# Transformer decoder layer: self-attention, cross-attention and block-quantised feed-forward

A Trainium2 kernel in raw Bass, and a series of changes to it. Each change is traced through the code, then its result is given.

The kernel handles 64 batch elements as 32 units of two, and `steps` runs every engine through the same skewed pipeline, in which `t.back(k)` names the unit that a stage works on. The first seven steps are unrolled, a loop then emits four steps per trip, and a tail drains the last units; `score_side` and `value_side` fold the weights after steps 1 and 2. PE fills the four banks of `ps_s` with scores and shares the four banks of `ps_f` among 21 named fills, where `bank_free` finds the previous fill of the same bank in `FILLS` and waits for its `out` count. ACT and DVE empty the banks, Pool computes low parts, roots and residual sums, and SP moves data between HBM and SBUF. Only semaphores order the engines: `done[name]` counts fills, `out[name]` counts reads of a bank, and further semaphores guard the two-slot SBUF buffers.

## The inputs

The reference program's inputs, by name, type and shape:

~~~text
x: float32 [64, 128, 256]
ctx_1024: float32 [64, 128, 256]
mask_BxSxS2_ik1: int32 [64, 128, 128]
L0_attn_w_q: float32 [256, 256]
L0_attn_w_k: float32 [256, 64]
L0_attn_w_v: float32 [256, 64]
L0_attn_w_o: float32 [256, 256]
L0_attn_g: float32 [256]
L0_xattn_Wq: float32 [1024, 256]
L0_xattn_bq: float32 [1024]
L0_xattn_Wk: float32 [1024, 256]
L0_xattn_bk: float32 [1024]
L0_xattn_Wv: float32 [1024, 256]
L0_xattn_bv: float32 [1024]
L0_xattn_Wo: float32 [256, 1024]
L0_xattn_bo: float32 [256]
L0_ffn_weight: float32 [256, 256]
L0_ffn_bias: float32 [256]
~~~

## The kernel

This version passes the check below. Parts that the changes do not touch are left out, as marked.

~~~python
from contextlib import ExitStack
import numpy as np
import concourse.bass as bass
from concourse import mybir
F32 = mybir.dt.float32
F32R = mybir.dt.float32r
BF16 = mybir.dt.bfloat16
I32 = mybir.dt.int32
ALU = mybir.AluOpType
ACT = mybir.ActivationFunctionType
AX_X = mybir.AxisListType.X
P = 128
B, S, D = 64, 128, 256
KC = D // P
PAIR = 2
UNITS = B // PAIR
HEADS, KV, DH = 16, 4, 16
DX = 1024
XC = DX // P
GROUPS = 4
W = PAIR * D
LAGS = 6
UNROLL = 4
FIRST = 7
LAST = FIRST + (UNITS - FIRST) // UNROLL * UNROLL
LN_EPS = 1e-5
RMS_EPS = float(np.finfo(np.float32).eps)
INV_SQRT_D = 1.0 / 16.0
INV_SQRT_DX = 1.0 / 32.0
FILL = -(2.0 ** 15) / INV_SQRT_DX
BLOCK = 32
NB = D // BLOCK
FP6_MAX = 7.5
MAGIC = 1.5 * 2.0 ** 20
TIE = 2.0 ** -19
EXPONENT = 0x7F800000
C_ID, C_RQ, C_RK, C_SEL, C_END = 0, P, 2 * P, 4 * P, 12 * P
FILLS = [("q", 1, 0), ("kv", 1, 1), ("mT0", 2, 2), ("ot0", 3, 3), ("ot1", 3, 0),
         ("V", 1, 2), ("G", 4, 1), ("snT", 3, 2), ("e", 4, 3), ("trc", 3, 1), ("pv0", 2, 0),
         ("mT1", 2, 2), ("wo", 3, 3), ("trx", 0, 1), ("U", 3, 0), ("trd", 5, 2),
         ("aT", 4, 3), ("pv1", 2, 1), ("au", 4, 2), ("trx2", 3, 0), ("ffn", 5, 3)]
NAMES = [name for name, _, _ in FILLS]
BANK = {name: at for name, _, at in FILLS}
PARTED = {"snT": 0, "trd": 1, "trx2": 0, "trx": 2}
class Step:
    def __init__(self, n, mod):
        self.n, self.mod = n, mod % 4
    def back(self, k):
        return Step(self.n - k, self.mod - k)
    def live(self):
        return not isinstance(self.n, int) or 0 <= self.n < UNITS
def at_least(eng, sem, n):
    if not isinstance(n, int) or n > 0:
        eng.wait_ge(sem, n)
def steps(eng, emit, score_side=None, value_side=None):
    for t in range(FIRST):
        emit(Step(t, t))
        if t == 1 and score_side is not None:
            score_side()
        if t == 2 and value_side is not None:
            value_side()
    with eng.Fori(0, (LAST - FIRST) // UNROLL) as i:
        for j in range(UNROLL):
            emit(Step(i * UNROLL + (FIRST + j), FIRST + j))
    for t in range(LAST, UNITS + LAGS - 1):
        emit(Step(t, t))
def decoder_layer(nc, x_d, ctx_d, mask_d, wq_d, wk_d, wv_d, wo_d, g_d, Wq_d, bq_d, Wk_d, bk_d,
                  Wv_d, bv_d, Wo_d, bo_d, fw_d, fb_d, const_d, out_d):
    with ExitStack() as stack:
        def sb(name, shape, dt=F32):
            return stack.enter_context(nc.sbuf_tensor(name, [P] + shape, dt))
        def sem(name):
            return stack.enter_context(nc.semaphore(name))
# ... lines 74 to 86 left out
        M_HL = sb("M_HL", [2, KC, D], F32R)
        wdT_HL = sb("wdT_HL", [2, KC, D], F32R)
        b_cols = sb("b_cols", [3, XC])
        N = sb("N", [KC, D])
# ... lines 91 to 99 left out
        x = sb("x", [4, PAIR, D])
        cx = sb("cx", [2, PAIR, D])
        mask = sb("mask", [2, PAIR * P], I32)
        masked = sb("masked", [2, PAIR * P], I32)
        stats = sb("stats", [3, PAIR, 6])
        mv = sb("mv", [3, 2, PAIR, 2])
        var = sb("var", [3, 2, PAIR])
        rstd = sb("rstd", [3, 2, PAIR])
        xn = sb("xn", [PAIR, D])
        xnT = sb("xnT", [2, KC, PAIR * P], F32R)
        qT = sb("qT", [2, PAIR, P])
        kT = sb("kT", [2, PAIR, P])
        kvT = sb("kvT", [PAIR, P])
        qHL = sb("qHL", [2, 2, 2, PAIR, P], F32R)
        kHL = sb("kHL", [2, 2, 2, PAIR, P], F32R)
        qS = sb("qS", [2, GROUPS, 2, PAIR, P], F32R)
        kS = sb("kS", [2, 2, 2, PAIR, P], F32R)
        V = sb("V", [2, PAIR, KV, 2 * DH])
        top = sb("top", [PAIR, GROUPS, 2, 2])
        topN = sb("topN", [PAIR, 2, P], BF16)
        topT = sb("topT", [PAIR, 2, P], BF16)
        O = sb("O", [PAIR, 4 * P])
        O_rec = sb("O_rec", [PAIR, HEADS])
        s = sb("s", [PAIR, D])
        sT = sb("sT", [2, KC, PAIR, P], F32R)
# ... lines 125 to 158 left out
        U = place_b[:, 6 * W:].rearrange("p (r b n) -> p r b n", r=2, b=PAIR)
        x1, x1b, xn2, xn3 = (place_c[:, k * 2 * W:(k + 1) * 2 * W]
                             .rearrange("p (r b n) -> p r b n", r=2, b=PAIR) for k in range(4))
        ps_s = stack.enter_context(nc.psum_tensor("ps_s", [P, GROUPS, 512], F32))
        ps_f = stack.enter_context(nc.psum_tensor("ps_f", [P, 4, 512], F32))
        def bank(name):
            return ps_f[:, BANK[name], :]
# ... lines 166 to 193 left out
        e_max_done, e_bias_done = sem("e_max_done"), sem("e_bias_done")
        a_done, a_rec_done = sem("a_done"), sem("a_rec_done")
        quant = sem("quant")
        quo_done, rnd_done = sem("quo_done"), sem("rnd_done")
        xd_done = sem("xd_done")
        set_pool, set_dve = sem("set_pool"), sem("set_dve")
        set_pe, set_act = sem("set_pe"), sem("set_act")
        x_u = x_d.rearrange("(u b) s d -> u s b d", b=PAIR)
        ctx_u = ctx_d.rearrange("(u b) s d -> u s b d", b=PAIR)
        mask_u = mask_d.rearrange("(u b) s t -> u s b t", b=PAIR)
        out_u = out_d.rearrange("(u b) s d -> u s b d", b=PAIR)
        block = stack.enter_context(nc.Block())
        K_ROWS = slice(0, KV * DH)
        STACK = 24 * 16 // 2
        QUANT = 6
        SET_DVE = 19
        @block.sync
        def _(sp):
            def rows(w, c):
                return w.rearrange("(c p) n -> p c n", c=c)
            def row_everywhere(v):
                return v.rearrange("(a n) -> a n", a=1).broadcast_to([P, D])
            def load_x(t):
                at_least(sp, out["wo"], t.n - 3)
                sp.dma_start(x[:, t.mod, :, :], x_u[t.n]).then_inc(x_in[t.mod], 16)
            load_x(Step(0, 0))
# ... lines 220 to 232 left out
            sp.dma_start(y_bias[:], row_everywhere(bo_d)).then_inc(rest_in, 16)
            sp.dma_start(f_bias[:], row_everywhere(fb_d)).then_inc(rest_in, 16)
            sp.dma_start(fw[:], rows(fw_d, KC)).then_inc(rest_in, 16)
            sp.dma_start(wo[:], rows(wo_d, KC)).then_inc(rest_in, 16)
            def load(t):
                if t.live() and not (isinstance(t.n, int) and t.n < 2):
                    load_x(t)
                uc = t.back(2)
                if uc.live():
                    at_least(sp, done["trc"], uc.n - 1)
                    sp.dma_start(cx[:, uc.mod % 2, :, :], ctx_u[uc.n]).then_inc(cx_in[uc.mod % 2], 16)
                um = t.back(3)
                if um.live():
                    at_least(sp, masked_done, um.n - 1)
                    sp.dma_start(mask[:, um.mod % 2, :].rearrange("p (b t) -> p b t", b=PAIR),
                                 mask_u[um.n]).then_inc(mask_in[um.mod % 2], 16)
                uy = t.back(6)
                if uy.live():
                    at_least(sp, out["ffn"], uy.n + 1)
                    sp.dma_start(out_u[uy.n], y[:, uy.mod % 2, :, :]).then_inc(y_out[uy.mod % 2], 16)
                us = t.back(1)
                if us.live():
                    r = us.mod % 2
                    at_least(sp, s2_done[1], 4 * us.n - 4)
                    for part, ready in enumerate((high_done, low_done)):
                        sp.wait_ge(ready[0], us.n + 1)
                        for copy in range(2):
                            q_rows = slice(32 * (2 * copy + part), 32 * (2 * copy + part) + 32)
                            for g in range(GROUPS):
# ... lines 262 to 273 left out
            for r in range(2):
                sp.wait_ge(y_out[r], 16 * (UNITS // 2))
        @block.tensor
        def _(pe):
# ... lines 278 to 297 left out
                for j in range(XC):
                    last = mm(ps_s[:, 1, D:D + 1], b_wide[:, 0, j, :], b_cols[:, 0, j:j + 1],
                              start=(j == 0), stop=(j == XC - 1))
                for c in range(KC):
                    for j in range(XC):
                        last = mm(ps_s[:, 1, D + 1 + c:D + 2 + c], Wk[:, j, c * P:(c + 1) * P],
                                  b_cols[:, 0, j:j + 1], start=(j == 0), stop=(j == XC - 1))
                last.then_inc(set_pe, 1)
                pe.wait_ge(set_act, 4)
                pe.wait_ge(set_dve, 12)
            def value_side():
                pe.wait_ge(value_in, 16)
                pe.wait_ge(out["pv1"], 1)
                for c in range(KC):
                    for j in range(XC):
                        last = mm(ps_f[:, 1, c * D:(c + 1) * D], Wv[:, j, c * P:(c + 1) * P],
                                  WoT[:, j, :], start=(j == 0), stop=(j == XC - 1))
                last.then_inc(set_pe, 1)
                for j in range(XC):
                    last = mm(ps_f[:, 3, 0:D], b_wide[:, 1, j, :], WoT[:, j, :],
                              start=(j == 0), stop=(j == XC - 1))
                last.then_inc(set_pe, 1)
                pe.wait_ge(xd_done, 1)
                pe.wait_ge(set_dve, SET_DVE - 1)
                for c in range(KC):
                    for o in range(KC):
                        last = tr(ps_f[:, 3, c * D + o * P:c * D + (o + 1) * P],
                                  xd[:, o, c * P:(c + 1) * P], ident)
                last.then_inc(set_pe, 1)
                pe.wait_ge(set_dve, SET_DVE)
            pe.wait_ge(attn_in, 16 * 5)
            pe.wait_ge(set_dve, 6)
            def bank_free(t, name):
                n = NAMES.index(name)
                while True:
                    n -= 1
                    if n < 0:
                        n, t = n + len(FILLS), t.back(1)
                    if isinstance(t.n, int) and t.n < 0:
                        return
                    before, lag, at = FILLS[n]
                    if at == BANK[name] and t.back(lag).live():
                        at_least(pe, out[before], t.n - lag + 1)
                        return
            def transposes(t, lag, name, src, ready, count, dtype=F32):
                v = t.back(lag)
                if not v.live():
                    return
                at_least(pe, ready, count(v))
                bank_free(t, name)
                for c in range(KC):
                    for b in range(PAIR):
                        k = c * PAIR + b
                        last = tr(bank(name)[:, k * P:(k + 1) * P], src(v, b, c), ident)
                last.then_inc(done[name], 1)
            def products(t, lag, name, lhsT, w, waits):
                v = t.back(lag)
                if not v.live():
                    return
                for sm in waits:
                    at_least(pe, sm, v.n + 1)
                bank_free(t, name)
                for b in range(PAIR):
                    for c in range(KC):
                        last = mm(bank(name)[:, b * D:(b + 1) * D], lhsT(v, b, c), w[:, c, :],
                                  start=(c == 0), stop=(c == KC - 1))
                last.then_inc(done[name], 1)
            def product_of_parts(to, lhsT, rhs):
                terms = [(i, j, c) for c in range(KC) for i, j in ((0, 0), (0, 1), (1, 0))]
                for n, (i, j, c) in enumerate(terms):
                    last = mm(to, lhsT(i, c), rhs(j, c), start=(n == 0), stop=(n == len(terms) - 1))
                return last
            def scores_for_max(t, b):
                v = t.back(2)
                if not v.live():
                    return
                r = v.mod % 2
                if b == 0:
                    pe.wait_ge(stacked[r], STACK * (v.n - r) + 2 * STACK)
                for g in range(GROUPS):
                    if b == 0:
                        at_least(pe, exp_done[1], 4 * v.n - 3 + g)
                    else:
                        pe.wait_ge(exp_done[0], 4 * v.n + g + 1)
                    for ch in range(2):
                        last = mm(ps_s[:, g, ch * 256:(ch + 1) * 256], qS[:, r, g, ch, b, :],
                                  kS[:, r, g % 2, :, b, :], start=True, stop=True)
                    if g % 2 == 1:
                        last.then_inc(s1_done[b], 1)
            def transpose_max(t, b):
                v = t.back(2)
                if not v.live():
                    return
                name = f"mT{b}"
                pe.wait_ge(top_done[b], v.n + 1)
                bank_free(t, name)
                to = bank(name)[:, 0:P].bitcast(BF16)
                for ch in range(2):
                    last = tr(to[:, ch * P:(ch + 1) * P], topN[:, b, ch, :], ident_bf[:])
                last.then_inc(done[name], 1)
            def scores(t, b):
                v = t.back(2)
                if not v.live():
                    return
                r = v.mod % 2
                pe.wait_ge(out[f"mT{b}"], v.n + 1)
                for g in range(GROUPS):
                    for h in range(2):
                        to = ps_s[:, g, h * 256:(h + 1) * 256]
                        mm(to, kS[:, r, g % 2, h, b, :], qS[:, r, g, :, b, :], start=True, stop=False)
                        last = mm(to, sel[:, g, h, :], topT[:, b, :, :], start=False, stop=True)
                    last.then_inc(s2_done[b], 1)
# ... lines 410 to 423 left out
            def transpose_out(t, b):
                v = t.back(3)
                if not v.live():
                    return
                name = f"ot{b}"
                pe.wait_ge(out[f"pv{b}"], v.n + 1)
                bank_free(t, name)
                for k in range(4):
                    last = tr(bank(name)[:, k * P:(k + 1) * P], O[:, b, k * P:(k + 1) * P], ident)
                last.then_inc(done[name], 1)
            def step(t):
                scores_for_max(t, 0)
                v = t.back(1)
                if v.live():
                    pe.wait_ge(low["trx"], v.n + 1)
                    bank_free(t, "q")
                    for ch in range(2):
                        last = product_of_parts(bank("q")[:, ch * 256:(ch + 1) * 256],
                                                lambda i, c: wq_HL[:, i, c, ch * P:(ch + 1) * P],
                                                lambda j, c: xnT[:, j, c, :])
                    last.then_inc(done["q"], 1)
                    bank_free(t, "kv")
                    product_of_parts(bank("kv")[:, 0:256], lambda i, c: wkv_HL[:, i, c, :],
                                     lambda j, c: xnT[:, j, c, :]).then_inc(done["kv"], 1)
                transpose_max(t, 0)
                transpose_out(t, 0)
                transpose_out(t, 1)
                scores(t, 0)
                v = t.back(1)
                if v.live():
                    pe.wait_ge(v_done, v.n + 1)
                    bank_free(t, "V")
                    for b in range(PAIR):
                        last = tr(bank("V")[:, b * P:(b + 1) * P], kvT[:, b, :], ident)
                    last.then_inc(done["V"], 1)
                v = t.back(4)
                if v.live():
                    pe.wait_ge(low["trx2"], v.n + 1)
                    bank_free(t, "G")
                    for c in range(KC):
                        last = product_of_parts(bank("G")[:, c * 256:(c + 1) * 256],
                                                lambda i, k: M_HL[:, i, k, c * P:(c + 1) * P],
                                                lambda j, k: xn2T[:, j, k, :])
                    last.then_inc(done["G"], 1)
                scores_for_max(t, 1)
                if t.back(3).live():
                    pe.wait_ge(out["ot0"], t.n - 2)
                transposes(t, 3, "snT", lambda v, b, c: s[:, b, c * P:(c + 1) * P],
                           out["ot1"], lambda v: v.n + 1)
# ... lines 473 to 487 left out
                if v.live():
                    pe.wait_ge(low["snT"], v.n + 1)
                    bank_free(t, "wo")
                    for b in range(PAIR):
                        last = product_of_parts(bank("wo")[:, b * D:(b + 1) * D],
                                                lambda i, c: sT[:, i, c, b, :],
                                                lambda j, c: wo_HL[:, j, c, :])
                    last.then_inc(done["wo"], 1)
                transposes(t, 0, "trx", lambda v, b, c: xn[:, b, c * P:(c + 1) * P],
                           xn_done[0], lambda v: v.n + 1)
# ... lines 498 to 501 left out
                if v.live():
                    pe.wait_ge(a_done, v.n + 1)
                    bank_free(t, "aT")
                    for b in range(PAIR):
                        last = tr(bank("aT")[:, b * P:(b + 1) * P], a[:, v.mod % 2, b, :], ident)
                    last.then_inc(done["aT"], 1)
                weighted_values(t, 1)
                v = t.back(4)
                if v.live():
                    pe.wait_ge(out["aT"], v.n + 1)
                    pe.wait_ge(out["U"], v.n + 1)
                    bank_free(t, "au")
                    for b in range(PAIR):
                        last = mm(bank("au")[:, b * D:(b + 1) * D], aT[:, v.mod % 2, b, :],
                                  U[:, v.mod % 2, b, :], start=True, stop=True)
                    last.then_inc(done["au"], 1)
                transposes(t, 3, "trx2", lambda v, b, c: xn2[:, v.mod % 2, b, c * P:(c + 1) * P],
                           xn_done[1], lambda v: v.n + 1)
                v = t.back(5)
                if v.live():
                    pe.wait_ge(low["trd"], v.n + 1)
                    bank_free(t, "ffn")
                    for b in range(PAIR):
                        last = product_of_parts(bank("ffn")[:, b * D:(b + 1) * D],
                                                lambda i, c: xdT[:, i, c, b, :],
                                                lambda j, c: wdT_HL[:, j, c, :])
                    last.then_inc(done["ffn"], 1)
            steps(pe, step, score_side, value_side)
        @block.scalar
        def _(act):
            def copy(to, src):
                return nc.scalar.activation(to, src, ACT.Copy)
            def score_side():
                for g in range(GROUPS):
                    act.wait_ge(set_pe, g + 1)
                    copy(WoT[:, 2 * g:2 * g + 2, :], ps_s[:, g, :]).then_inc(set_act, 1)
            def value_side():
                act.wait_ge(set_pe, 9)
                copy(wdT_HL[:, 0, :, :], ps_f[:, 3, :]).then_inc(set_act, 1)
                act.wait_ge(set_dve, SET_DVE)
            act.wait_ge(set_pool, 5)
            def take(t, lag, name, to, free):
                v = t.back(lag)
                if v.live():
                    act.wait_ge(done[name], v.n + 1)
                    for sm in free:
                        at_least(act, sm, v.n - 1)
                    copy(to(v.mod % 2), bank(name)).then_inc(out[name], 1)
            def take_parts(t, lag, name, to, reader):
                v = t.back(lag)
                if v.live():
# ... lines 553 to 558 left out
                    elif name == "trx2":
                        act.wait_ge(low["snT"], v.n + 1)
                    else:
                        at_least(act, low[name], v.n)
                    copy(staged[:, slot, :], bank(name)).then_inc(out[name], 1)
            def take_max(t, b):
                v = t.back(2)
                if v.live():
                    act.wait_ge(done[f"mT{b}"], v.n + 1)
                    at_least(act, s2_done[b], 4 * v.n)
                    copy(topT[:, b, :, :], bank(f"mT{b}")[:, 0:P].bitcast(BF16))\
                        .then_inc(out[f"mT{b}"], 1)
            def exps(t, b):
                v = t.back(2)
                if v.live():
                    at_least(act, done[f"pv{b}"], v.n)
                    for g in range(GROUPS):
                        act.wait_ge(s2_done[b], 4 * v.n + g + 1)
                        nc.scalar.activation(prob[:, b, g, :, :, :], ps_s[:, g, :], ACT.Exp,
                                             scale=INV_SQRT_D).then_inc(exp_done[b], 1)
            def take_values(t, b):
                v = t.back(2)
                if v.live():
                    act.wait_ge(done[f"pv{b}"], v.n + 1)
                    at_least(act, done[f"ot{b}"], v.n)
                    copy(O[:, b, :], bank(f"pv{b}")).then_inc(out[f"pv{b}"], 1)
            def step(t):
                v = t.back(1)
                if v.live():
                    act.wait_ge(done["kv"], v.n + 1)
                    at_least(act, done["V"], v.n)
                    copy(kvT[:], bank("kv")[:, 0:256]).then_inc(v_done, 1)
                take_max(t, 0)
                if v.live():
                    r = v.mod % 2
                    at_least(act, stacked[r], STACK * (v.n - r))
                    act.wait_ge(out["q"], v.n + 1)
                    copy(qHL[:, r, 0, :, :, :], qT[:]).then_inc(high_done[0], 1)
                    act.wait_ge(out["kv"], v.n + 1)
                    copy(kHL[K_ROWS, r, 0, :, :, :], kT[K_ROWS]).then_inc(high_done[1], 1)
                exps(t, 0)
                if v.live():
                    act.wait_ge(done["V"], v.n + 1)
                    at_least(act, done["pv1"], v.n - 1)
                    copy(V[:, v.mod % 2, :, :, 0:DH],
                         bank("V")[:, 0:256].rearrange("p (b v k d) -> p b v k d", b=PAIR, v=2,
                                                       k=KV)[:, :, 1, :, :])\
                        .then_inc(out["V"], 1)
                v = t.back(4)
                if v.live():
                    act.wait_ge(done["G"], v.n + 1)
                    at_least(act, done["e"], v.n - 1)
                    for c in range(KC):
                        last = nc.scalar.activation(GT[:, v.mod % 2, c, :, :],
                                                    bank("G")[:, c * 256:(c + 1) * 256],
                                                    ACT.Identity, bias=G_bias[:, c:c + 1])
                    last.then_inc(out["G"], 1)
                take_parts(t, 3, "snT", sT[:, 0, :, :, :], "wo")
                v = t.back(4)
# ... lines 618 to 645 left out
                if v.live():
                    act.wait_ge(done["aT"], v.n + 1)
                    at_least(act, done["au"], v.n - 1)
                    copy(aT[:, v.mod % 2, :, :], bank("aT")[:, 0:256]).then_inc(out["aT"], 1)
                take_values(t, 1)
                take_parts(t, 3, "trx2", xn2T[:, 0, :, :], "G")
            steps(act, step, score_side, value_side)
        def wide(ap, shape):
            return ap.broadcast_to(shape)
        FLAT = [P, PAIR * NB, BLOCK]
        def blocks(ap):
            return ap.rearrange("p b (k j) -> p (b k) j", j=BLOCK)
        @block.vector
        def _(dve):
            V_ = nc.vector
            def block_maxima(m, src):
                V_.tensor_reduce(amax[:], blocks(src), AX_X, ALU.max,
                                 apply_absolute_value=True).then_inc(quant, 1)
            def block_scales(m):
                dve.wait_ge(quant, QUANT * m + 1)
                at_least(dve, xd_done, m)
                V_.tensor_scalar(scale[:], amax[:], float(np.float32(1 / FP6_MAX)), 1e-30,
                                 ALU.mult, ALU.max).then_inc(quant, 1)
                dve.wait_ge(quant, QUANT * m + 2)
                V_.reciprocal(inv_scale[:], scale[:]).then_inc(quant, 1)
            def power_below(m):
                dve.wait_ge(quo_done, m + 1)
                V_.tensor_scalar(step_c[:].bitcast(I32), quo[:].bitcast(I32), EXPONENT, None,
                                 ALU.bitwise_and).then_inc(quant, 1)
            def grid_step(m):
                dve.wait_ge(quant, QUANT * m + 4)
                V_.tensor_scalar(step_c[:], step_c[:], 1.0, MAGIC, ALU.max, ALU.mult)\
                    .then_inc(quant, 1)
            def round_to_step(m):
                dve.wait_ge(quant, QUANT * m + 5)
                V_.scalar_tensor_tensor(rnd[:], quo[:], -TIE, step_c[:], ALU.add, ALU.add)\
                    .then_inc(quant, 1)
            def split(w_, parts, n):
                V_.tensor_copy(parts[:, 0, :, :], w_).then_inc(set_dve, 1)
                dve.wait_ge(set_dve, n)
                V_.tensor_tensor(parts[:, 1, :, :], w_, parts[:, 0, :, :].bitcast(F32), ALU.subtract)\
                    .then_inc(set_dve, 1)
            def score_side():
                dve.wait_ge(score_in, 16 * 5)
                V_.tensor_copy(b_wide[:], wide(b_cols[:, 1:3, :].unsqueeze(3), [P, 2, XC, P]))\
                    .then_inc(set_dve, 1)
                V_.tensor_copy(ident_bf[:], ident).then_inc(set_dve, 1)
                V_.tensor_copy(sel[:], const[:, C_SEL:C_END].rearrange("p (g v n) -> p g v n",
                                                                       g=GROUPS, v=2))\
# ... lines 695 to 701 left out
            def value_side():
                dve.wait_ge(rest_in, 16 * 4)
                block_maxima(0, fw[:])
                block_scales(0)
                for c in range(KC):
                    V_.tensor_tensor(wo[:, c, c * P:(c + 1) * P], wo[:, c, c * P:(c + 1) * P], ident,
                                     ALU.add).then_inc(set_dve, 1)
                power_below(0)
                grid_step(0)
                round_to_step(0)
                dve.wait_ge(set_dve, 14)
                split(wo[:], wo_HL, 15)
                dve.wait_ge(set_pe, 7)
                V_.tensor_copy(N[:], ps_f[:, 1, :]).then_inc(set_dve, 1)
                dve.wait_ge(set_pe, 8)
                V_.tensor_tensor(y_bias[:], ps_f[:, 3, 0:D], y_bias[:], ALU.add).then_inc(set_dve, 1)
                dve.wait_ge(set_act, 5)
                V_.tensor_tensor(wdT_HL[:, 1, :, :],
                                 ps_f[:, 3, :].rearrange("p (c n) -> p c n", c=KC),
                                 wdT_HL[:, 0, :, :].bitcast(F32), ALU.subtract).then_inc(set_dve, 1)
                dve.wait_ge(set_dve, SET_DVE)
            dve.wait_ge(attn_in, 16 * 5)
# ... lines 724 to 730 left out
            def carry_wait():
                V_.tensor_copy(carrier[:, 0:1], carrier[:, 1:2])
            def start_moments(n, src):
                for b in range(PAIR):
                    V_.bn_stats(stats[:, n, b, :], src[:, b, :]).then_inc(st_done[n], 1)
            def finish_moments(n, v, factor, eps):
                dve.wait_ge(st_done[n], 2 * v.n + 2)
                carry_wait()
                r = v.mod % 2
                for b in range(PAIR):
                    V_.bn_aggr(mv[:, n, r, b, :], stats[:, n, b, :]).then_inc(mv_done[n], 1)
                dve.wait_ge(mv_done[n], 2 * v.n + 2)
                V_.tensor_scalar(var[:, n, r, :], mv[:, n, r, :, 1], factor, eps, ALU.mult, ALU.add)\
                    .then_inc(var_done[n], 1)
            def normalise(n, v, src, to):
                r = v.mod % 2
                dve.wait_ge(rstd_done[n], v.n + 1)
                for b in range(PAIR):
                    last = V_.tensor_scalar(to[:, b, :], src[:, b, :], mv[:, n, r, b, 0:1],
                                            rstd[:, n, r, b:b + 1], ALU.subtract, ALU.mult)
                last.then_inc(xn_done[n], 1)
            def maxima(t, b):
                v = t.back(2)
                if not v.live():
                    return
                for k in range(2):
                    dve.wait_ge(s1_done[b], 2 * v.n + k + 1)
                    V_.tensor_reduce(top[:, b, 2 * k:2 * k + 2, :, :],
                                     ps_s[:, 2 * k:2 * k + 2, :].rearrange("p g (h k) -> p g h k", h=4),
                                     AX_X, ALU.max).then_inc(max_done[b], 1)
                dve.wait_ge(max_done[b], 2 * v.n + 2)
                at_least(dve, done[f"mT{b}"], v.n)
                part = topN[:, b, :, :].rearrange("p c (g v two) -> p g c v two", g=GROUPS, two=2)
                V_.tensor_copy(part[:, :, :, 0:2, 0], top[:, b, :, :, :]).then_inc(hi_done[b], 1)
                dve.wait_ge(hi_done[b], v.n + 1)
                V_.tensor_tensor(part[:, :, :, 0:2, 1], top[:, b, :, :, :], part[:, :, :, 0:2, 0],
                                 ALU.subtract).then_inc(top_done[b], 1)
            def divide_by_sums(t, b):
                v = t.back(3)
                if not v.live():
                    return
                name = f"ot{b}"
                heads = bank(name).rearrange("p (h d) -> p h d", d=2 * DH)
                dve.wait_ge(done[name], v.n + 1)
                V_.reciprocal(O_rec[:, b, :].unsqueeze(2), heads[:, :, DH:DH + 1]).then_inc(rec_done, 1)
                at_least(dve, done["snT"], v.n)
                dve.wait_ge(rec_done, 2 * v.n + b + 1)
                V_.tensor_tensor(s[:, b, :].rearrange("p (h d) -> p h d", d=DH), heads[:, :, 0:DH],
                                 wide(O_rec[:, b, :].unsqueeze(2), [P, HEADS, DH]), ALU.mult)\
                    .then_inc(out[name], 1)
            def step(t):
                maxima(t, 0)
                v = t.back(1)
                if v.live():
                    at_least(dve, low_done[0], v.n)
                    dve.wait_ge(done["q"], v.n + 1)
                    V_.tensor_tensor(qT[:].rearrange("p c b n -> p (c b) n"),
                                     bank("q").rearrange("p (k n) -> p k n", n=P),
                                     wide(rope_q.unsqueeze(1), [P, 4, P]), ALU.mult)\
                        .then_inc(out["q"], 1)
                w = t.back(5)
                if w.live():
                    normalise(2, w, x2[:, w.mod % 2, :, :], xn3[:, w.mod % 2, :, :])
                if v.live():
                    at_least(dve, low_done[1], v.n)
                    dve.wait_ge(v_done, v.n + 1)
                    V_.tensor_tensor(kT[K_ROWS],
                                     wide(bank("kv")[K_ROWS, 0:256].rearrange("p (b n) -> p b n", b=PAIR)
                                          .unsqueeze(1), [KV * DH, 2, PAIR, P]),
                                     wide(rope_k[K_ROWS].unsqueeze(2), [KV * DH, 2, PAIR, P]), ALU.mult)\
                        .then_inc(out["kv"], 1)
                divide_by_sums(t, 0)
                divide_by_sums(t, 1)
                if w.live():
                    dve.wait_ge(xn_done[2], w.n + 1)
# ... lines 806 to 838 left out
                if w.live():
                    q = w.mod % 2
                    dve.wait_ge(done["wo"], w.n + 1)
                    at_least(dve, x1b_done, w.n - 1)
                    V_.tensor_tensor(x1[:, q, :, :], bank("wo"), x[:, w.mod, :, :], ALU.add)\
                        .then_inc(out["wo"], 1)
                if v.live():
                    dve.wait_ge(where_done, v.n + 1)
                    V_.tensor_reduce(e_top[:, r, :], em[:, r, :, :], AX_X, ALU.max)\
                        .then_inc(e_max_done, 1)
                if w.live():
                    dve.wait_ge(out["wo"], w.n + 1)
                    start_moments(1, x1[:, q, :, :])
                if v.live():
# ... lines 853 to 879 left out
                if v.live():
                    dve.wait_ge(done["au"], v.n + 1)
                    dve.wait_ge(a_rec_done, v.n + 1)
                    dve.wait_ge(x1b_done, v.n + 1)
                    at_least(dve, x2b_done, v.n - 1)
                    for b in range(PAIR):
                        last = V_.scalar_tensor_tensor(x2[:, r, b, :], bank("au")[:, b * D:(b + 1) * D],
                                                       a_rec[:, r, b:b + 1], x1b[:, r, b, :],
                                                       ALU.mult, ALU.add)
                    last.then_inc(out["au"], 1)
                    dve.wait_ge(out["au"], v.n + 1)
                    start_moments(2, x2[:, r, :, :])
                    finish_moments(2, v, 1.0, LN_EPS)
                v = t.back(5)
                if v.live():
                    r = v.mod % 2
                    dve.wait_ge(done["ffn"], v.n + 1)
                    dve.wait_ge(x2b_done, v.n + 1)
                    at_least(dve, y_out[r], 8 * (v.n - r))
                    V_.tensor_tensor(y[:, r, :, :], bank("ffn"), x2b[:, r, :, :], ALU.add)\
                        .then_inc(out["ffn"], 1)
            steps(dve, step, score_side, value_side)
        @block.gpsimd
        def _(pool):
            G_ = nc.gpsimd
            G_.memset(minus_half[:], -0.5).then_inc(set_pool, 1)
            G_.memset(fill[:], FILL).then_inc(set_pool, 1)
            G_.memset(topN[:], 0.0).then_inc(set_pool, 1)
            G_.memset(V[:], 1.0).then_inc(set_pool, 1)
            G_.memset(carrier[:], 0.0).then_inc(set_pool, 1)
            pool.wait_ge(set_pool, 5)
            def to_quotients(m, src):
                pool.wait_ge(quant, QUANT * m + 3)
                G_.tensor_tensor(quo[:], blocks(src), wide(inv_scale[:].unsqueeze(2), FLAT),
                                 ALU.mult).then_inc(quo_done, 1)
            def to_values(m, to):
                pool.wait_ge(quant, QUANT * m + 6)
                G_.tensor_tensor(rnd[:], rnd[:], step_c[:], ALU.subtract).then_inc(rnd_done, 1)
                pool.wait_ge(rnd_done, m + 1)
                G_.tensor_tensor(blocks(to), rnd[:], wide(scale[:].unsqueeze(2), FLAT),
                                 ALU.mult).then_inc(xd_done, 1)
            def value_side():
                pool.wait_ge(rest_in, 16 * 4)
                to_quotients(0, fw[:])
                to_values(0, xd[:])
                pool.wait_ge(set_dve, SET_DVE)
            def root(n, v):
                if v.live():
                    r = v.mod % 2
                    pool.wait_ge(var_done[n], v.n + 1)
                    at_least(pool, xn_done[n], v.n - 1)
                    G_.tensor_tensor(rstd[:, n, r, :], var[:, n, r, :], minus_half[:], ALU.pow)\
                        .then_inc(rstd_done[n], 1)
            def take_low(t, lag, name, parts):
                v = t.back(lag)
                if v.live():
                    pool.wait_ge(out[name], v.n + 1)
                    G_.tensor_tensor(parts[1], staged[:, PARTED[name], :], parts[0].bitcast(F32),
                                     ALU.subtract).then_inc(low[name], 1)
            def by_part(ap, pattern):
                return [ap[:, part].rearrange(pattern) for part in range(2)]
            xnT_parts = by_part(xnT, "p c n -> p (c n)")
            sT_parts = by_part(sT, "p c b n -> p (c b n)")
            xn2T_parts = by_part(xn2T, "p c n -> p (c n)")
            xdT_parts = by_part(xdT, "p c b n -> p (c b n)")
            def step(t):
                v = t.back(1)
                if v.live():
                    r = v.mod % 2
                    for n, (full, parts, rows) in enumerate(((qT, qHL, slice(0, P)), (kT, kHL, K_ROWS))):
                        pool.wait_ge(high_done[n], v.n + 1)
                        G_.tensor_tensor(parts[rows, r, 1, :, :, :], full[rows],
                                         parts[rows, r, 0, :, :, :].bitcast(F32), ALU.subtract)\
                            .then_inc(low_done[n], 1)
                v = t.back(5)
                if v.live():
                    to_quotients(v.n + 1, xn3[:, v.mod % 2, :, :])
                root(0, t)
                take_low(t, 3, "snT", sT_parts)
                if v.live():
                    at_least(pool, done["trd"], v.n)
                    to_values(v.n + 1, xd[:])
                v = t.back(3)
                root(1, v)
                take_low(t, 0, "trx", xnT_parts)
                if v.live():
                    r = v.mod % 2
                    at_least(pool, out["au"], v.n - 1)
                    G_.tensor_tensor(x1b[:, r, :, :], x1[:, r, :, :],
                                     wide(y_bias[:].unsqueeze(1), [P, PAIR, D]), ALU.add)\
                        .then_inc(x1b_done, 1)
                take_low(t, 5, "trd", xdT_parts)
                take_low(t, 3, "trx2", xn2T_parts)
                v = t.back(4)
                root(2, v)
                if v.live():
                    r = v.mod % 2
                    at_least(pool, out["ffn"], v.n - 1)
                    G_.tensor_tensor(x2b[:, r, :, :], x2[:, r, :, :],
                                     wide(f_bias[:].unsqueeze(1), [P, PAIR, D]), ALU.add)\
                        .then_inc(x2b_done, 1)
            steps(pool, step, value_side=value_side)
def shape_constants():
    f32 = np.float32
    dim = np.arange(DH)
    theta = np.power(f32(10000.0), (-2.0 * (dim // 2) / DH).astype(f32)).astype(f32)
    ang = (np.arange(S, dtype=f32)[:, None] * theta[None, :]).astype(f32)
    sign = np.where(np.arange(S) % 2 == 1, -1.0, 1.0).astype(f32)
    rope = (np.cos(ang) + sign[:, None] * np.sin(ang)).astype(f32)
    rows = np.tile(rope.T, (P // DH, 1))
    odd = (np.arange(P) // DH % 2).astype(f32)[:, None]
    out = np.zeros((P, C_END), f32)
    out[:, C_ID:C_ID + P] = np.eye(P, dtype=f32)
    out[:, C_RQ:C_RQ + P] = rows
    out[:, C_RK:C_RK + P] = rows * (1 - odd)
    out[:, C_RK + P:C_RK + 2 * P] = rows * odd
    for g in range(GROUPS):
        for h in range(2):
            at = C_SEL + (2 * g + h) * P
            out[32 * g + 2 * h:32 * g + 2 * h + 2, at:at + P] = -1.0
    return out
_INS = ["x", "ctx_1024", "mask_BxSxS2_ik1", "L0_attn_w_q", "L0_attn_w_k", "L0_attn_w_v", "L0_attn_w_o",
        "L0_attn_g", "L0_xattn_Wq", "L0_xattn_bq", "L0_xattn_Wk", "L0_xattn_bk", "L0_xattn_Wv",
        "L0_xattn_bv", "L0_xattn_Wo", "L0_xattn_bo", "L0_ffn_weight", "L0_ffn_bias"]
def kernel(**inputs):
# ... lines 1005 to 1008 left out
    for name in _INS:
        arr = np.ascontiguousarray(inputs[name])
        arrays[f"in_{name}"] = arr
        args.append(nc.dram_tensor(f"in_{name}", arr.shape, mybir.dt.from_np(arr.dtype),
                                   kind="ExternalInput").ap())
    arrays["in_const"] = shape_constants()
    args.append(nc.dram_tensor("in_const", (P, C_END), F32, kind="ExternalInput").ap())
    out = nc.dram_tensor("out", (B, S, D), F32, kind="ExternalOutput").ap()
# ... lines 1017 to 1020 left out
~~~

## The check

Each version is built for the chip and then run in the instruction-level simulator with its race detector on. The run must end, and the outputs must be finite and agree with the reference within bounds. A version can fail by a data race (a PSUM bank conflict among them), a semaphore race, a deadlock, NaN or inf, wrong values, a read of memory that it has not written, or a refusal by the build. The simulator fills memory that was never written with NaN and refuses most reads of bytes that still belong to an earlier tile.

## Change 1, to the kernel above

~~~diff
--- before.py
+++ after.py
@@ -109,7 +109,7 @@
         xnT = sb("xnT", [2, KC, PAIR * P], F32R)
         qT = sb("qT", [2, PAIR, P])
         kT = sb("kT", [2, PAIR, P])
-        kvT = sb("kvT", [PAIR, P])
+        vT = sb("vT", [PAIR, P])
         qHL = sb("qHL", [2, 2, 2, PAIR, P], F32R)
         kHL = sb("kHL", [2, 2, 2, PAIR, P], F32R)
         qS = sb("qS", [2, GROUPS, 2, PAIR, P], F32R)
@@ -203,7 +203,7 @@
         mask_u = mask_d.rearrange("(u b) s t -> u s b t", b=PAIR)
         out_u = out_d.rearrange("(u b) s d -> u s b d", b=PAIR)
         block = stack.enter_context(nc.Block())
-        K_ROWS = slice(0, KV * DH)
+        K_ROWS, V_ROWS = slice(0, KV * DH), slice(KV * DH, 2 * KV * DH)
         STACK = 24 * 16 // 2
         QUANT = 6
         SET_DVE = 19
@@ -307,7 +307,7 @@
                 pe.wait_ge(set_dve, 12)
             def value_side():
                 pe.wait_ge(value_in, 16)
-                pe.wait_ge(out["pv1"], 1)
+                pe.wait_ge(out["kv"], 2)
                 for c in range(KC):
                     for j in range(XC):
                         last = mm(ps_f[:, 1, c * D:(c + 1) * D], Wv[:, j, c * P:(c + 1) * P],
@@ -454,7 +454,8 @@
                     pe.wait_ge(v_done, v.n + 1)
                     bank_free(t, "V")
                     for b in range(PAIR):
-                        last = tr(bank("V")[:, b * P:(b + 1) * P], kvT[:, b, :], ident)
+                        last = tr(bank("V")[:, 64 * b:64 * b + 64], vT[V_ROWS, b, :],
+                                  ident[V_ROWS, V_ROWS])
                     last.then_inc(done["V"], 1)
                 v = t.back(4)
                 if v.live():
@@ -587,7 +588,7 @@
                 if v.live():
                     act.wait_ge(done["kv"], v.n + 1)
                     at_least(act, done["V"], v.n)
-                    copy(kvT[:], bank("kv")[:, 0:256]).then_inc(v_done, 1)
+                    copy(vT[V_ROWS, :, :], bank("kv")[V_ROWS, 0:256]).then_inc(v_done, 1)
                 take_max(t, 0)
                 if v.live():
                     r = v.mod % 2
~~~

The change copies only the value rows of bank `kv` into `vT`, transposes them into 64 columns per batch, and makes PE's `value_side` wait on `out["kv"]`. Two things are to be checked: whether ACT's copy into `V` reads the columns of bank `V` that the transposes write, and whether `out["kv"]` at 2 means that all earlier contents of `ps_f[:, 1]` were read.

The transposes write `bank("V")[:, 64 * b:64 * b + 64]`, which is columns 0 to 63 for batch 0 and 64 to 127 for batch 1. ACT's copy still takes `bank("V")[:, 0:256]` as `(b v k d)` with `v=2` and keeps index 1 of `v`. At 128 columns per batch that reads 64 to 127 for batch 0, which hold batch 1's values, and 192 to 255 for batch 1.

The first `V` fill belongs to unit 0 in step 1. The other fills of bank 2 are `mT0`, `snT`, `mT1`, `trd` and `au`, with lags 2, 3, 2, 5 and 4, so none has run. The next, `mT0` in step 2, waits for `out["V"]` at 1, which is this copy. Columns 192 to 255 are therefore unwritten when ACT reads them.

`out["kv"]` reaches 2 with DVE's product for unit 1, but after that `kv` fill PE still puts `trx` and `pv1` into bank 1 in step 2. ACT's read of `pv1` is not covered, a second fault. It lies after step 2, so the unwritten read in step 1 comes first.

Verdict: it reads memory that it has not written, or goes out of bounds.

Result: the version read memory that it had not written, or went out of bounds.

~~~text
RuntimeError: Attempt to read data for psum tensor ps_f (id: 2) accessed memory that's partially uninitialized
~~~

## Change 2, to the kernel above

~~~diff
--- before.py
+++ after.py
@@ -943,6 +943,7 @@
             xn2T_parts = by_part(xn2T, "p c n -> p (c n)")
             xdT_parts = by_part(xdT, "p c b n -> p (c b n)")
             def step(t):
+                root(2, t.back(5))
                 v = t.back(1)
                 if v.live():
                     r = v.mod % 2
@@ -953,6 +954,11 @@
                             .then_inc(low_done[n], 1)
                 v = t.back(5)
                 if v.live():
+                    r = v.mod % 2
+                    at_least(pool, out["ffn"], v.n - 1)
+                    G_.tensor_tensor(x2b[:, r, :, :], x2[:, r, :, :],
+                                     wide(f_bias[:].unsqueeze(1), [P, PAIR, D]), ALU.add)\
+                        .then_inc(x2b_done, 1)
                     to_quotients(v.n + 1, xn3[:, v.mod % 2, :, :])
                 root(0, t)
                 take_low(t, 3, "snT", sT_parts)
@@ -970,14 +976,6 @@
                         .then_inc(x1b_done, 1)
                 take_low(t, 5, "trd", xdT_parts)
                 take_low(t, 3, "trx2", xn2T_parts)
-                v = t.back(4)
-                root(2, v)
-                if v.live():
-                    r = v.mod % 2
-                    at_least(pool, out["ffn"], v.n - 1)
-                    G_.tensor_tensor(x2b[:, r, :, :], x2[:, r, :, :],
-                                     wide(f_bias[:].unsqueeze(1), [P, PAIR, D]), ALU.add)\
-                        .then_inc(x2b_done, 1)
             steps(pool, step, value_side=value_side)
 def shape_constants():
     f32 = np.float32
~~~

The change moves Pool's `root(2)` to the start of the step and its `x2b` addition to before `to_quotients`, both at lag 5 instead of 4. Two things are to be checked: whether `x2` still holds the unit when Pool reads it, and whether DVE's waits on `rstd_done[2]` and `x2b_done` are met without Pool waiting on work queued behind them.

`x2` has two slots, chosen by `v.mod % 2`. DVE writes unit n in its step n + 4, and Pool now reads it in step n + 5. The next writer of that slot is unit n + 2, in DVE's step n + 6, and `at_least(dve, x2b_done, v.n - 1)` there asks for n + 1, so Pool's addition for unit n is finished. The data has arrived too: `root(2, t.back(5))` waits for `var_done[2]` at n + 1, which DVE raises after its wait on `out["au"]`.

`root(2)` leaves the end of step n + 4 for the start of step n + 5, with no Pool work between, so `normalise(2)` finds `rstd_done[2]` ahead of all else in Pool's step. The addition then stands behind `high_done` at n + 5, which rests on `out["q"]` and `out["kv"]`, early in DVE's step n + 5, and behind `out["ffn"]` at n - 1, from DVE's step n + 3. DVE asks for `x2b_done` at n + 1 only in the last block of step n + 5; its `au` block there asks for n, given in Pool's step n + 4. Steps 5 to 36 cover units 0 to 31.

Verdict: it passes the check.

Result: the version passed the check.

## Change 3, to the kernel above

~~~diff
--- before.py
+++ after.py
@@ -307,7 +307,7 @@
                 pe.wait_ge(set_dve, 12)
             def value_side():
                 pe.wait_ge(value_in, 16)
-                pe.wait_ge(out["pv1"], 1)
+                pe.wait_ge(out["kv"], 2)
                 for c in range(KC):
                     for j in range(XC):
                         last = mm(ps_f[:, 1, c * D:(c + 1) * D], Wv[:, j, c * P:(c + 1) * P],
~~~

The change makes PE's `value_side` wait for `out["kv"]` to reach 2 where it waited for `out["pv1"]` to reach 1. Two things are to be checked: whether that count means that every earlier fill of `ps_f[:, 1]`, `trx` and `pv1` included, was read, and whether DVE raises `out["kv"]` twice before it enters its own `value_side`.

By `FILLS`, bank 1 takes `kv`, `G`, `trc`, `trx` and `pv1`; with lags 4 and 3, `G` and `trc` are not live by step 2. Step 2 therefore fills it with `kv` of unit 1, `trx` of unit 2 and `pv1` of unit 0, in that order. `bank_free(t, "trx")` already waits for `out["kv"]` at 2, and the same walk from `pv1` gives `out["trx"]` at 3, so those two were read. For `pv1`, ACT's `copy(O[:, b, :], bank(f"pv{b}"))` waits for `done["pv1"]` and raises `out["pv1"]` when it has read all 512 columns. Nothing PE waits on before the product in `value_side` counts that read.

DVE raises `out["kv"]` with its `kT` product in steps 1 and 2, both before its own `value_side`. The new wait is thus satisfied before PE even issues `pv1`, and holds nothing back.

Once `value_in` is met, the first `mm` of `value_side` writes `ps_f[:, 1, 0:D]` while ACT may still be reading `pv1` there. The Trainium skill's PSUM page says two engines on one bank and quadrant collide without arbitration, and the product also replaces unread sums.

Verdict: it fails with a data race.

Result: the version failed with a data race.

~~~text
PsumBankConflict: PSUM bank conflict (core 0): Activation READ(ps_f) and the earlier PE WRITE(ps_f) both use PSUM bank 5, partitions 0-31, and nothing orders them: the earlier instruction is PE instruction #177 and engine Activation is only synchronized with PE instructions through #176. Two engines may not access one 2048-byte PSUM bank within the same 32-partition quadrant at the same time, reads included and whether or not their bytes overlap (here partitions 0-127 on PE and 0-127 on Activation): the bank is one single-ported RAM per partition and the hardware does not arbitrate. On trn2 the NEFF runs to completion and NRT reports TRAINIUM_NC_ERROR_TYPE_PSUM_COLLISION (NRT_EXEC_COMPLETED_WITH_ERR, code 1004), a colliding read can return corrupted data and a colliding Activation or DVE write is mostly dropped; measured for every pairing of a PE write, an Activation read or write and a DVE read or write in one block, clean across quadrants and across banks. Order the two with a semaphore wait, or put them on different banks. (neuron-cc's scheduler fences such pairs, in a pass concourse does not run; Tile serializes the accesses to each PSUM bank.)
[cut]
~~~

## Change 4, to the kernel above

~~~diff
--- before.py
+++ after.py
@@ -109,7 +109,7 @@
         xnT = sb("xnT", [2, KC, PAIR * P], F32R)
         qT = sb("qT", [2, PAIR, P])
         kT = sb("kT", [2, PAIR, P])
-        kvT = sb("kvT", [PAIR, P])
+        vT = sb("vT", [PAIR, P])
         qHL = sb("qHL", [2, 2, 2, PAIR, P], F32R)
         kHL = sb("kHL", [2, 2, 2, PAIR, P], F32R)
         qS = sb("qS", [2, GROUPS, 2, PAIR, P], F32R)
@@ -203,7 +203,7 @@
         mask_u = mask_d.rearrange("(u b) s t -> u s b t", b=PAIR)
         out_u = out_d.rearrange("(u b) s d -> u s b d", b=PAIR)
         block = stack.enter_context(nc.Block())
-        K_ROWS = slice(0, KV * DH)
+        K_ROWS, V_ROWS = slice(0, KV * DH), slice(KV * DH, 2 * KV * DH)
         STACK = 24 * 16 // 2
         QUANT = 6
         SET_DVE = 19
@@ -454,7 +454,8 @@
                     pe.wait_ge(v_done, v.n + 1)
                     bank_free(t, "V")
                     for b in range(PAIR):
-                        last = tr(bank("V")[:, b * P:(b + 1) * P], kvT[:, b, :], ident)
+                        last = tr(bank("V")[:, 64 * b:64 * b + 64], vT[V_ROWS, b, :],
+                                  ident[V_ROWS, V_ROWS])
                     last.then_inc(done["V"], 1)
                 v = t.back(4)
                 if v.live():
@@ -587,7 +588,7 @@
                 if v.live():
                     act.wait_ge(done["kv"], v.n + 1)
                     at_least(act, done["V"], v.n)
-                    copy(kvT[:], bank("kv")[:, 0:256]).then_inc(v_done, 1)
+                    copy(vT[V_ROWS, :, :], bank("kv")[V_ROWS, 0:256]).then_inc(v_done, 1)
                 take_max(t, 0)
                 if v.live():
                     r = v.mod % 2
@@ -601,8 +602,7 @@
                     act.wait_ge(done["V"], v.n + 1)
                     at_least(act, done["pv1"], v.n - 1)
                     copy(V[:, v.mod % 2, :, :, 0:DH],
-                         bank("V")[:, 0:256].rearrange("p (b v k d) -> p b v k d", b=PAIR, v=2,
-                                                       k=KV)[:, :, 1, :, :])\
+                         bank("V")[:, 0:128].rearrange("p (b k d) -> p b k d", b=PAIR, k=KV))\
                         .then_inc(out["V"], 1)
                 v = t.back(4)
                 if v.live():
~~~

The change copies only the value rows of bank `kv` into `vT`, transposes them into 64 columns per batch, and reads columns 0:128 of bank `V`. Two things are to be checked: whether `ident[V_ROWS, V_ROWS]` is the identity on the partitions that `vT[V_ROWS, b, :]` occupies, and whether the `(b k d)` reading matches the columns and head order the transposes write.

`V_ROWS` is rows 64 to 127, and `shape_constants` stores `np.eye(P)` for the transposes. Rows and columns 64 to 127 of that matrix have a one at row 64 + j, column 64 + j, which is column j of the slice, and lie on partitions 64 to 127, where `vT[V_ROWS, b, :]` lies. The Trainium skill's TensorE page gives a transpose as `in.T @ identity` and lists 64 among the legal start partitions. Output column j of batch b therefore holds row 64 + j of `vT`. The contraction spans only those 64 partitions, so the rows of `vT` that ACT's copy does not write are not read.

The two transposes fill columns `64 * b` to `64 * b + 63`, 128 in all, and `last.then_inc(done["V"], 1)` follows both. ACT reads `bank("V")[:, 0:128]` as `(b k d)` with 2, 4 and 16, so column 64b + 16k + d is `kv` row 64 + 16k + d. The version it starts from took column 128b + 64 + 16k + d of a full transpose, which is the same row. `v_done`, `done["V"]` and `out["V"]` keep their places, and DVE reads `bank("kv")[K_ROWS, 0:256]` directly.

Verdict: it passes the check.

Result: the version passed the check.
